# A change to a kernel

A Trainium2 kernel in raw Bass. Each change is traced through the code before it is run; then its result is given, and at the end why.

## The inputs

From the reference program:

~~~python
kernel_name = 'mk_decoder_postln_d1_seqx_r8_b52e7f'
~~~

The reference program's inputs, by name, type and shape:

~~~text
x: float32 [8, 256, 128]
ctx_1024: float32 [8, 256, 128]
L0_attn_Wq: float32 [128, 128]
L0_attn_bq: float32 [128]
L0_attn_Wk: float32 [128, 128]
L0_attn_bk: float32 [128]
L0_attn_Wv: float32 [128, 128]
L0_attn_bv: float32 [128]
L0_attn_Wo: float32 [128, 128]
L0_attn_bo: float32 [128]
L0_xattn_Wq: float32 [128, 128]
L0_xattn_bq: float32 [128]
L0_xattn_Wk: float32 [128, 128]
L0_xattn_bk: float32 [128]
L0_xattn_Wv: float32 [128, 128]
L0_xattn_bv: float32 [128]
L0_xattn_Wo: float32 [128, 128]
L0_xattn_bo: float32 [128]
L0_ffn_wqkv: float32 [2, 128, 1536]
L0_ffn_q_scale: float32 [2, 64]
L0_ffn_k_scale: float32 [2, 64]
L0_ffn_wo: float32 [2, 512, 128]
L0_ffn_ln_g: float32 [2, 128]
L0_ffn_ln_b: float32 [2, 128]
L0_ffn_w1: float32 [2, 128, 682]
L0_ffn_b1: float32 [2, 682]
L0_ffn_w2: float32 [2, 341, 128]
L0_ffn_b2: float32 [2, 128]
~~~

## The kernel

This version passes the check below. Parts that the changes do not touch are left out, as marked.

~~~python
from contextlib import ExitStack
import concourse.bass as bass
from concourse import mybir
F32 = mybir.dt.float32
F32R = mybir.dt.float32r
BF16 = mybir.dt.bfloat16
ALU = mybir.AluOpType
ACT = mybir.ActivationFunctionType
AX = mybir.AxisListType
P = 128
B = 8
T = 256
NT = T // P
H = 16
HD = 8
G = H // 4
EPS = 1e-5
STAGES = ("self", "cross", "ffn")
SM_SCALE = float(1.0 / (HD ** 0.5))
def ds(start, size):
    return bass.ds(start, size)
class Shared:
    pass
def apart(eng, sh):
    eng.sem_inc(sh.passed, 1)
class AttnMisc:
    FULL = ["xT", "oT1", "v", "mT1", "cT", "wo", "oT0", "mT0"]
    FIRST = {-1: ["xT", "v", "mT0"], 0: ["xT", "v", "mT1", "oT0", "mT0"],
             B - 1: ["oT1", "mT1", "cT", "wo", "oT0"], B: ["oT1", "cT", "wo"]}
    @classmethod
    def before(cls, step, use):
        if isinstance(step, int) and step in cls.FIRST:
            base = {-1: 0, 0: 3, B - 1: 8 * (B - 1), B: 8 * (B - 1) + 5}[step]
            return base + cls.FIRST[step].index(use)
        return step * 8 + cls.FULL.index(use)
def attention_stage(nc, sh, name, causal, dram, x_dram, ctx_dram):
# ... lines 37 to 39 left out
    with ctx:
        def sb(what, shape, dt=F32):
            return ctx.enter_context(nc.sbuf_tensor(f"{name}_{what}", shape, dt))
        def sem(what):
            return sh.stack.enter_context(nc.semaphore(f"{name}_{what}"))
# ... lines 45 to 56 left out
        xT = sb("xT", [P, 2, T])
        cT = sb("cT", [P, 2, T]) if cross else xT
        x_res = sb("x_res", [P, 2, NT, P])
        low = sb("low", [P, 2, T])
        qs = sb("qs", [P, 2, G, T], F32R)
        ks = sb("ks", [P, 2, G, T], F32R)
        qm = sb("qm", [P, 2, G, T], F32R)
        va = sb("va", [P, 2, NT, H, 32])
        probs = sb("probs", [P, 2, NT, 2, T])
        negmax = sb("negmax", [P, 2, NT, H])
        msp = sb("msp", [P, 2, NT, H, 32])
        o_sb = sb("o_sb", [P, 2, 2, T])
# ... lines 69 to 76 left out
        bank = sh.bank
        S, TB, O, PR, MISC = bank[0:2], bank[2:4], bank[4:6], bank[6], bank[7]
# ... lines 79 to 91 left out
        proj_out = sem("proj_out")
        s_done = sem("s_done")
        max_done = sem("max_done")
        mhi_ready = sem("mhi_ready")
        msp_ready = sem("msp_ready")
        st_done = sem("st_done")
        exp_done = sem("exp_done")
        pv_done = sem("pv_done")
        o_out = sem("o_out")
# ... lines 101 to 107 left out
        PARTS = (0, 1, 3, 4)
        before = AttnMisc.before
        def wait(eng, s, value):
            if not isinstance(value, int) or value > 0:
                eng.wait_ge(s, value)
        def misc_begin(eng, step, use):
            wait(eng, misc_free, before(step, use))
        def misc_filled(eng, step, use):
            eng.wait_ge(misc_done, before(step, use) + 1)
        def misc_read(eng, step, use):
            eng.wait_ge(misc_free, before(step, use) + 1)
        def steps(eng, body, last_step=True):
            body(-1, 0)
            body(0, 1)
            with eng.Fori(0, (B - 2) // 2) as i:
                body(i * 2 + 1, 0)
                body(i * 2 + 2, 1)
            body(B - 1, 0)
            body(B, 1)
        def has_front(step):
            return not isinstance(step, int) or step < B - 1
        def has_mid(step):
            return not isinstance(step, int) or 0 <= step < B
        def has_tail(step):
            return not isinstance(step, int) or step > 0
        block = ctx.enter_context(nc.Block())
# ... lines 134 to 141 left out
            def load(n, ring):
                if not (isinstance(n, int) and n < 2):
                    misc_read(eng, n - 3, "xT")
                    apart(eng, sh)
                    eng.wait_ge(res_ready, n - 1)
                    apart(eng, sh)
                if not cross:
                    eng.dma_start(x_in[:, ring, :, :], x_dram[:, ds(n * NT, NT), :]).then_inc(x_loaded[ring], 16)
                else:
                    eng.dma_start(c_in[:, ring, :, :], ctx_dram[:, ds(n * NT, NT), :]).then_inc(c_loaded[ring], 16)
# ... lines 152 to 159 left out
        def _(eng):
            eng.memset(va[:], 0.0).then_inc(prep_pool, 1)
            eng.wait_ge(prep_pool, 1)
            eng.memset(va[:, :, :, :, HD:HD + 1], 1.0).then_inc(prep_pool, 1)
            eng.memset(msp[:], 0.0).then_inc(prep_pool, 1)
            eng.wait_ge(loaded, 128)
# ... lines 166 to 186 left out
        def _(eng):
# ... lines 188 to 192 left out
            for n in range(2):
# ... lines 194 to 197 left out
                mm = eng.matmul(PR[:, n * 8 + G:n * 8 + G + 1],
                                selrow[0:1, n, :, :].rearrange("p j c -> p (j c)"), sh.one[0:1, 0:1],
                                start=True, stop=True)
            mm.then_inc(prep_pe, 1)
            eng.wait_ge(prep_dve, 2)
            eng.wait_ge(prep_pool, 3)
            def in_transposes(n, ring):
                misc_begin(eng, n - 1, "xT")
                if cross:
                    eng.wait_ge(x_copied, n + 1)
                half = n // 2 if isinstance(n, int) else (n - ring) // 2
                eng.wait_ge(c_loaded[ring], half * 16 + 16)
                for t in range(NT):
                    tr = eng.transpose(MISC[:, t * P:t * P + P], x_in[:, ring, t, :], sh.ident[:, :])
                if cross:
                    for t in range(NT):
                        tr = eng.transpose(MISC[:, T + t * P:T + t * P + P], c_in[:, ring, t, :], sh.ident[:, :])
                tr.then_inc(misc_done, 1)
            def project(n, ring, k):
                gp, which = k // 2, k % 2
                if k == 0:
                    misc_read(eng, n - 1, "xT")
                wait(eng, proj_out, n * 4 + k)
                src = xT if which == 0 else cT
                for gi in range(2):
                    mm = eng.matmul(PR[:, gi * T:gi * T + T],
                                    wS[:, which, 2 * gp + gi, :, :].rearrange("p j c -> p (j c)"),
                                    src[:, ring, :], start=True, stop=True)
                mm.then_inc(proj_done, 1)
            def scores(n, ring, u):
                gp, j = u // 4, u % 4
                if j == 0:
                    eng.wait_ge(proj_out, n * 4 + 2 * gp + 2)
                for t in range(NT):
                    wait(eng, max_done, n * 16 + 2 * u + t - 1)
                    for gi in range(2):
                        g = 2 * gp + gi
                        mm = eng.matmul(S[t][:, gi * T:gi * T + T], qs[32 * j:32 * j + 32, ring, g, t * P:t * P + P],
                                        ks[32 * j:32 * j + 32, ring, g, :], start=True, stop=not causal)
                        if causal:
                            mm = eng.matmul(S[t][:, gi * T + t * P:gi * T + t * P + P], sh.ident_b[:, :],
                                            sh.causal[:, :], start=False, stop=True)
                    mm.then_inc(s_done, 1)
            def scores_T(n, ring, u):
                gp, j = u // 4, u % 4
                if j == 0:
                    misc_read(eng, n if gp else n - 1, "mT1" if gp else "mT0")
                for t in range(NT):
                    wait(eng, exp_done, n * 16 + 2 * u + t - 1)
                    q0 = t * P if causal else 0
                    for gi in range(2):
                        g = 2 * gp + gi
                        mm = eng.matmul(TB[t][:, gi * T:gi * T + T],
                                        ks[32 * j:32 * j + 32, ring, g, t * P:t * P + P],
                                        qm[32 * j:32 * j + 32, ring, g, :], start=True, stop=not causal)
                        if causal:
                            mm = eng.matmul(TB[t][:, gi * T + q0:gi * T + q0 + P], sh.ident_b[:, :],
                                            sh.causal_T[:, :], start=False, stop=True)
                    mm.then_inc(st_done, 1)
            def values(n, ring, u):
                gp, j = u // 4, u % 4
                eng.wait_ge(exp_done, n * 16 + 2 * u + 2)
                if u == 0:
                    misc_read(eng, n - 1, "v")
                if j == 0:
                    wait(eng, o_out, n * 2 + gp - 1)
                for gi in range(2):
                    h = 4 * (2 * gp + gi) + j
                    for t in range(NT):
                        q0 = t * P if causal else 0
                        mm = eng.matmul(O[gp][32 * j:32 * j + 32, gi * T + q0:gi * T + T],
                                        va[:, ring, t, h, :], probs[:, u % 2, t, gi, q0:T],
                                        start=(t == 0), stop=(t == NT - 1))
                mm.then_inc(pv_done, 1)
            def max_transposes(step, n, ring, gp):
                use = f"mT{gp}"
                misc_begin(eng, step, use)
                eng.wait_ge(msp_ready, n * 2 + gp + 1)
                for gi in range(2):
                    for t in range(NT):
                        g = 2 * gp + gi
                        tr = eng.transpose(MISC[:, gi * T + t * P:gi * T + t * P + P],
                                           msp[:, ring, t, 4 * g:4 * g + 4, :].rearrange("p h c -> p (h c)"),
                                           sh.ident[:, :])
                tr.then_inc(misc_done, 1)
            def out_transposes(step, n, gp):
                misc_begin(eng, step, f"oT{gp}")
                eng.wait_ge(o_out, n * 2 + gp + 1)
                for t in range(NT):
                    for gi in range(2):
                        tr = eng.transpose(MISC[:, (t * 2 + gi) * P:(t * 2 + gi) * P + P],
                                           o_sb[:, gp, gi, t * P:t * P + P], sh.ident[:, :])
                tr.then_inc(misc_done, 1)
            def step(b, other):
                own = 1 - other
                for slot in range(8):
# ... lines 294 to 298 left out
                        if slot == 3:
                            max_transposes(b, b, own, 1)
                        scores_T(b, own, slot)
                    if has_tail(b) and slot == 0:
                        values(b - 1, other, 7)
                    if has_mid(b) and slot > 0:
                        values(b, own, slot - 1)
                    if has_front(b) and slot in PARTS:
                        project(b + 1, other, PARTS.index(slot))
                    if has_mid(b) and slot < 2:
                        scores(b, own, slot + 6)
                    if has_front(b) and slot >= 2:
                        scores(b + 1, other, slot - 2)
                    if has_tail(b):
                        if slot == 1:
                            out_transposes(b, b - 1, 1)
                        if slot == 4:
                            misc_begin(eng, b, "cT")
# ... lines 317 to 320 left out
                        if slot == 5:
                            misc_begin(eng, b, "wo")
                            for t in range(NT):
                                mm = eng.matmul(MISC[:, t * P:t * P + P], ctxT[:, t * P:t * P + P],
                                                wT[:, 3, :], start=True, stop=True)
                            mm.then_inc(misc_done, 1)
                    if has_front(b) and slot == 2:
                        misc_begin(eng, b, "v")
                        for t in range(NT):
                            mm = eng.matmul(MISC[:, t * P:t * P + P], cT[:, other, t * P:t * P + P],
                                            wT[:, 2, :], start=True, stop=True)
                        mm.then_inc(misc_done, 1)
                    if has_mid(b) and slot == 6:
                        out_transposes(b, b, 0)
            steps(eng, step)
        @block.scalar
        def _(eng):
            eng.preload_act_table_set("natural_log_exp_and_others")
            eng.wait_ge(prep_dve, 3)
            def exps(n, u):
                if u < 2:
                    wait(eng, pv_done, n * 8 + u - 1)
                else:
                    eng.wait_ge(pv_done, n * 8 + u - 1)
                for t in range(NT):
                    eng.wait_ge(st_done, n * 16 + 2 * u + t + 1)
                    q0 = t * P if causal else 0
                    eng.activation(probs[:, u % 2, t, :, q0:T],
                                   TB[t][:, :].rearrange("p (g q) -> p g q", g=2)[:, :, q0:T],
                                   ACT.Exp, scale=SM_SCALE).then_inc(exp_done, 1)
            def evac_out(n, gp):
                eng.wait_ge(pv_done, n * 8 + 4 * gp + 4)
                eng.activation(o_sb[:, gp, :, :].rearrange("p g q -> p (g q)"), O[gp][:, :],
                               ACT.Copy).then_inc(o_out, 1)
            def step(b, other):
                for slot in range(8):
                    if has_front(b) and slot == 0:
                        misc_filled(eng, b, "xT")
                        if cross:
                            eng.activation(cT[:, other, :], MISC[:, T:2 * T], ACT.Copy)
                        eng.activation(xT[:, other, :], MISC[:, 0:T], ACT.Copy).then_inc(misc_free, 1)
                    if has_mid(b):
                        exps(b, slot)
                    if has_tail(b) and slot == 0:
                        evac_out(b - 1, 1)
                    if has_mid(b) and slot == 4:
                        evac_out(b, 0)
                    if has_front(b) and slot in PARTS:
                        k = PARTS.index(slot)
# ... lines 370 to 377 left out
                    if has_tail(b):
# ... lines 379 to 381 left out
                        if slot == 6:
                            eng.wait_ge(mv_ready, b)
                            eng.activation(lnv[:, :], mv[:, :, 1], ACT.Ln, bias=sh.eps[:, 0:1]).then_inc(ln_ready, 1)
                            eng.wait_ge(ln_ready, b)
                            eng.activation(rstd[:, :], lnv[:, :], ACT.Exp, scale=-0.5).then_inc(rstd_ready, 1)
            steps(eng, step)
        @block.vector
        def _(eng):
# ... lines 390 to 416 left out
            def projected(n, ring, k):
                gp, which = k // 2, k % 2
                dst = qs if which == 0 else ks
                eng.wait_ge(low_ready, n * 4 + k + 1)
                for gi in range(2):
                    g = 2 * gp + gi
                    out = eng.scalar_tensor_tensor(out=dst[:, ring, g, :], in0=PR[:, gi * T:gi * T + T],
                                                   scalar=cols[:, which, g:g + 1], in1=low[:, gi, :],
                                                   op0=ALU.add, op1=ALU.subtract)
                out.then_inc(proj_out, 1)
            def maxima(n, ring, u):
                gp, j = u // 4, u % 4
                for t in range(NT):
                    nk = (t + 1) * P if causal else T
                    eng.wait_ge(s_done, n * 16 + 2 * u + t + 1)
                    h = 8 * gp + j
                    eng.tensor_reduce(negmax[:, ring, t, h:h + 5:4],
                                      S[t][:, :].rearrange("p (g k) -> p g k", g=2)[:, :, 0:nk],
                                      AX.X, ALU.max, negate=True).then_inc(max_done, 1)
            def spread_maxima(n, ring, gp):
                hs = slice(8 * gp, 8 * gp + 8)
                eng.wait_ge(max_done, n * 16 + 8 * gp + 8)
                eng.tensor_copy(msp[:, ring, :, hs, 0:1].bitcast(F32R),
                                negmax[:, ring, :, hs].rearrange("p t (h a) -> p t h a", a=1))\
                   .then_inc(mhi_ready, 1)
                eng.wait_ge(mhi_ready, n * 2 + gp + 1)
                eng.tensor_tensor(msp[:, ring, :, hs, 1], negmax[:, ring, :, hs], msp[:, ring, :, hs, 0],
                                  ALU.subtract).then_inc(msp_ready, 1)
            def less_maxima(step, ring, gp):
                misc_filled(eng, step, f"mT{gp}")
                eng.tensor_tensor(qm[:, ring, 2 * gp:2 * gp + 2, :].rearrange("p g q -> p (g q)"), MISC[:, :],
                                  qs[:, ring, 2 * gp:2 * gp + 2, :].rearrange("p g q -> p (g q)").bitcast(F32),
                                  ALU.add).then_inc(misc_free, 1)
            def normalize(step, n, gp):
                misc_filled(eng, step, f"oT{gp}")
                o4 = MISC[:, :].rearrange("p (t g j c) -> p t (g j) c", t=NT, g=2, j=4)
                eng.reciprocal(rden[:, gp, :, :, :].rearrange("p t g j -> p t (g j)"), o4[:, :, :, HD])\
                   .then_inc(rden_ready, 1)
                eng.wait_ge(rden_ready, n * 2 + gp + 1)
                for t in range(NT):
                    out = eng.tensor_tensor(
                        ctxn[:, t, gp * 64:gp * 64 + 64].rearrange("p (h c) -> p h c", c=HD),
                        o4[:, t, :, 0:HD],
                        rden[:, gp, t, :, :].rearrange("p g (j a) -> p (g j) a", a=1).broadcast_to([P, 8, HD]),
                        ALU.mult)
                    out.then_inc(ctx_ready, 1)
                eng.wait_ge(ctx_ready, n * 4 + gp * 2 + 2)
                eng.sem_inc(misc_free, 1)
            def step(b, other):
                own = 1 - other
                for slot in range(8):
# ... lines 468 to 479 left out
                        if slot == 5:
                            spread_maxima(b + 1, other, 0)
                    if has_tail(b):
                        if slot == 1:
                            normalize(b, b - 1, 1)
                        if slot == 5:
                            misc_filled(eng, b, "wo")
# ... lines 487 to 503 left out
                                                        mv[:, t, 0:1], rstd[:, t:t + 1],
                                                        ALU.subtract, ALU.mult)
                            out.then_inc(x_ready, 1)
                    if has_front(b) and slot == 2:
                        misc_filled(eng, b, "v")
                        for t in range(NT):
                            out = eng.tensor_tensor(va[:, other, t, :, 0:HD],
# ... lines 511 to 517 left out
L = 2
FH = 8
FD = 64
INNER = FH * FD
HID = 341
HIDS = [128, 128, HID - 256]
BAND = 192
NORM2 = 2.0 ** 20
START = 1
MIN_NORM2 = 1e-24
class FfnMisc:
    FULL = ["hT", "wo", "xT", "mean", "var"]
    PER_LAYER = 5 * B
    @classmethod
    def before(cls, layer, step, use):
        if isinstance(step, int) and (step <= 0 or step >= B - 1):
            base = {-1: 0, 0: 1, B - 1: 5 * (B - 1) - 3, B: 5 * (B - 1) + 1}[step]
            at = 0 if step <= 0 else cls.FULL.index(use) - 1
            assert at >= 0 and (use == "hT") == (step <= 0)
            return layer * cls.PER_LAYER + (base + at)
        return layer * cls.PER_LAYER + step * 5 + (cls.FULL.index(use) - 3)
def ffn_stage(nc, sh, dram):
    (wqkv_d, qscale_d, kscale_d, wo_d, lng_d, lnb_d, w1_d, b1_d, w2_d, b2_d, rot_d, band_d, band0_d) = dram
    ctx = ExitStack()
    with ctx:
        def sb(what, shape, dt=F32):
            return ctx.enter_context(nc.sbuf_tensor(f"ffn_{what}", shape, dt))
        def sem(what):
            return sh.stack.enter_context(nc.semaphore(f"ffn_{what}"))
# ... lines 547 to 554 left out
        wo = sb("wo", [P, 4, P])
# ... lines 556 to 566 left out
        sums = sb("sums", [P, 4, 2, T])
# ... lines 568 to 572 left out
        negmax = sb("negmax", [P, 2, FH, NT])
# ... lines 574 to 576 left out
        probs = sb("probs", [P, 2, P + T])
# ... lines 578 to 589 left out
        PR, NV, S, PT, OT, MISC = sh.bank[0], sh.bank[1], sh.bank[2:4], sh.bank[4], sh.bank[5:7], sh.bank[7]
# ... lines 591 to 609 left out
        s_done = sem("s_done")
        max_done = sem("max_done")
        exp_done = sem("exp_done")
# ... lines 613 to 616 left out
        pv_done = sem("pv_done")
        o_out = sem("o_out")
# ... lines 619 to 633 left out
            def _(eng):
                for count in counts:
                    eng.sem_inc(count, START)
        before = FfnMisc.before
        A_LOADS, F_LOADS = 14, 12
        NV_USES = 6
        def misc_begin(eng, l, step, use):
            eng.wait_ge(misc_free, START + before(l, step, use))
        def misc_filled(eng, l, step, use):
            eng.wait_ge(misc_done, START + before(l, step, use) + 1)
        def misc_read(eng, l, step, use):
            eng.wait_ge(misc_free, START + before(l, step, use) + 1)
        def steps(eng, l, body):
            body(l, -1, 0)
            body(l, 0, 1)
            with eng.Fori(0, (B - 2) // 2) as i:
                body(l, i * 2 + 1, 0)
                body(l, i * 2 + 2, 1)
            body(l, B - 1, 0)
            body(l, B, 1)
        def has_front(step):
            return not isinstance(step, int) or step < B - 1
        def has_mid(step):
            return not isinstance(step, int) or 0 <= step < B
        def has_tail(step):
            return not isinstance(step, int) or step > 0
        CHUNKS = {1: [0], 2: [1], 3: [2], 4: [3], 5: [4], 6: [5], 7: [6, 7]}
        NORMS = {3: 0, 5: 1, 7: 2}
# ... lines 662 to 668 left out
                def row(d):
                    return d[ds(l, 1), :].rearrange("a n -> (a n)")
                def column(d, a, b):
                    return d[ds(l, 1), a:b].rearrange("a n -> n a")
# ... lines 673 to 699 left out
        def _(eng):
# ... lines 701 to 708 left out
            with eng.Fori(0, L) as l:
# ... lines 710 to 719 left out
                def copy_in(n, ring):
                    if not (isinstance(n, int) and n < 2):
                        eng.wait_ge(proj_done, START + (l * B + n - 2) * 8 + 1)
                    apart(eng, sh)
                    eng.tensor_copy(x_in[:, ring, :, :], sh.x[:, ds(n * NT, NT), :]).then_inc(x_copied, 1)
                def add(n, c):
                    eng.wait_ge(turned_ready, START + (l * B + n) * 8 + c + 1)
                    eng.tensor_tensor(sums[:, c // 2, c % 2, :], turned[:, c % 2, 0, :], turned[:, c % 2, 1, :],
                                      ALU.add).then_inc(summed, 1)
                def scale(n, ring, i):
                    eng.wait_ge(inv_ready, START + (l * B + n) * 4 + i + 1)
                    eng.wait_ge(summed, START + (l * B + n) * 8 + 2 * i + 2)
                    eng.tensor_tensor(qk[:, ring, i, :, :].rearrange("p a t -> p (a t)"),
                                      sums[:, i, :, :].rearrange("p a t -> p (a t)"), inv[:, i % 2, :],
                                      ALU.mult).then_inc(qk_ready, 1)
# ... lines 735 to 760 left out
        def _(eng):
            eng.wait_ge(pool_set, 7)
            eng.wait_ge(const_set, 1)
            with eng.Fori(0, L) as l:
                eng.wait_ge(wa_in, (l + 1) * (16 * A_LOADS))
                eng.wait_ge(tables, (l + 1) * 6)
                def project(n, ring, c):
                    i, which = c // 2, c % 2
                    if c == 0:
                        misc_read(eng, l, n - 1, "hT")
                    eng.wait_ge(turned_ready, START + (l * B + n) * 8 + c)
                    at = which * INNER + i * P
                    eng.matmul(PR[:, 0:T], wqkv[:, at:at + P], hT[:, ring, :], start=True, stop=True)
                    eng.matmul(PR[:, T:2 * T],
                               wrot[:, at // FD:at // FD + 2, :, :].rearrange("p g s d -> p (g s d)"),
                               hT[:, ring, :], start=True, stop=True).then_inc(proj_done, 1)
                def norms(n, i, nth):
                    eng.wait_ge(squared, START + (l * B + n) * 8 + 2 * i + 2)
                    eng.wait_ge(nv_free, START + (l * B + n) * NV_USES + nth)
                    eng.matmul(NV[:, :], ones_head[:, :], squares[:, i % 2, :, :].rearrange("p a t -> p (a t)"),
                               start=True, stop=True).then_inc(nv_done, 1)
                def values_in(n, ring, t, nth):
                    eng.wait_ge(nv_free, START + (l * B + n) * NV_USES + nth)
                    eng.matmul(NV[:, :], hT[:, ring, t * P:t * P + P], wqkv[:, 2 * INNER:3 * INNER],
                               start=True, stop=True).then_inc(nv_done, 1)
                def scores(n, ring, h):
                    i, p = h // 2, 64 * (h % 2)
                    if h % 2 == 0:
                        eng.wait_ge(qk_ready, START + (l * B + n) * 4 + i + 1)
                    eng.wait_ge(exp_done, START + (l * B + n) * 8 + max(h - 1, 0))
                    bank = S[h % 2]
                    q, k = qk[p:p + 64, ring, i, 0, :], qk[p:p + 64, ring, i, 1, :]
                    eng.matmul(bank[:, 0:P], q[:, 0:P], k[:, 0:P], start=True, stop=False)
                    eng.matmul(bank[:, 0:P], sh.ident_b[:, :], band0[:, :], start=False, stop=True)
                    eng.matmul(bank[:, P:P + BAND], q[:, P:T], k[:, T - BAND:T], start=True, stop=False)
                    eng.matmul(bank[:, P:P + BAND], sh.ident_b[:, :], band[:, :], start=False,
                               stop=True).then_inc(s_done, 1)
                def prob_transposes(n, h):
                    eng.wait_ge(probs_ready, START + (l * B + n) * 8 + h + 1)
                    eng.wait_ge(pt_out, START + (l * B + n) * 8 + h)
                    for k in range(3):
                        tr = eng.transpose(PT[:, k * P:k * P + P], probs[:, h % 2, k * P:k * P + P], sh.ident[:, :])
                    tr.then_inc(pt_done, 1)
                def values(n, ring, h):
                    i, p = h // 2, 64 * (h % 2)
                    eng.wait_ge(pt_out, START + (l * B + n) * 8 + h + 1)
                    if h % 4 == 0:
                        eng.wait_ge(o_out, START + (l * B + n) * 2 + (h // 4 - 1 if h else 0))
                    out = OT[i // 2][p:p + 64, (i % 2) * T:(i % 2) * T + T]
                    eng.matmul(out, v[:, ring, 0, h * FD:h * FD + FD], probsT[:, h % 2, 0:T], start=True, stop=False)
                    eng.matmul(out[:, P:T], v[:, ring, 1, h * FD:h * FD + FD], probsT[:, h % 2, T:T + P],
                               start=False, stop=True).then_inc(pv_done, 1)
# ... lines 813 to 873 left out
                def up(m, place):
                    for j in range(3):
                        eng.wait_ge(hid_ready, START + (l * 4 + m) * 3)
                        for n in range(2):
                            at = n * HID + j * P
                            mm = eng.matmul(sh.bank[2 * j + n][0:HIDS[j], :], w1[:, at:at + HIDS[j]],
                                            hn[:, ds(m * (2 * T), 2 * T)], start=True, stop=True)
                        mm.then_inc(w1_done, 1)
                def down(m, place):
                    eng.wait_ge(hid_ready, START + (l * 4 + m) * 3 + 3)
                    eng.wait_ge(x_ready, START + l * 4 + m)
                    for t in range(4):
                        for j in range(3):
                            mm = eng.matmul(sh.bank[6 + place][:, t * P:t * P + P],
                                            hid[0:HIDS[j], place, j, t * P:t * P + P], w2[0:HIDS[j], j, :],
                                            start=(j == 0), stop=(j == 2))
                    mm.then_inc(w2_done, 1)
                up(0, 0)
                with eng.Fori(0, 1) as i:
# ... lines 893 to 900 left out
        def _(eng):
            eng.wait_ge(pool_set, 7)
            with eng.Fori(0, L) as l:
                eng.preload_act_table_set("natural_log_exp_and_others")
                def shifted(dst, out_sem):
                    eng.activation(dst[0:64, 0:T], MISC[0:64, 0:T], ACT.Copy)
                    eng.activation(dst[64:128, 1:T], MISC[64:128, 0:T - 1], ACT.Copy).then_inc(out_sem, 1)
                def inverses(n, i):
                    eng.wait_ge(clip_ready, START + (l * B + n) * 4 + i + 1)
                    eng.wait_ge(inv_ready, START + (l * B + n) * 4 + i)
                    eng.activation(logs[:, :], clipped[:, i % 2, :], ACT.Ln, scale=NORM2).then_inc(log_ready, 1)
                    eng.wait_ge(log_ready, START + (l * B + n) * 4 + i + 1)
                    eng.wait_ge(qk_ready, START + (l * B + n) * 4 + max(i - 1, 0))
                    eng.activation(inv[:, i % 2, :], logs[:, :], ACT.Exp, scale=-0.5).then_inc(inv_ready, 1)
                def exps(n, ring, h):
                    eng.wait_ge(max_done, START + (l * B + n) * 16 + 2 * h + 2)
                    eng.wait_ge(probs_ready, START + (l * B + n) * 8 + max(h - 1, 0))
                    for t in range(NT):
                        a, w = (0, P) if t == 0 else (P, BAND)
                        ex = eng.activation(raw[:, h % 2, a:a + w], S[h % 2][:, a:a + w], ACT.Exp,
                                            bias=negmax[:, ring, h, t:t + 1],
                                            accum_out=den[:, ring, h, t:t + 1])
                    ex.then_inc(exp_done, 1)
                def evac_out(n, half):
                    eng.wait_ge(pv_done, START + (l * B + n) * 8 + 4 * half + 4)
                    eng.activation(oT[:, 2 * half:2 * half + 2, :].rearrange("p c t -> p (c t)"), OT[half][:, :],
                                   ACT.Copy).then_inc(o_out, 1)
                def step(l, b, other):
                    own = 1 - other
                    for slot in range(8):
# ... lines 931 to 950 left out
                        if has_tail(b):
# ... lines 952 to 959 left out
                            if slot == 6:
# ... lines 961 to 963 left out
                                misc_read(eng, l, b, "var")
                                eng.activation(rstd[:, :], lnv[:, :], ACT.Exp, scale=-0.5).then_inc(rstd_ready, 1)
                steps(eng, l, step)
                eng.preload_act_table_set("gelu_and_others")
# ... lines 968 to 975 left out
        def _(eng):
# ... lines 977 to 980 left out
            with eng.Fori(0, L) as l:
                eng.wait_ge(tables, (l + 1) * 6)
                def turn(n, c):
                    i, which = c // 2, c % 2
                    N = l * B + n
                    eng.wait_ge(squared, START + N * 8 + c + 1)
                    eng.wait_ge(summed, START + N * 8 + max(c - 1, 0))
                    eng.tensor_tensor(turned[:, c % 2, :, :].rearrange("p a t -> p (a t)"), PR[:, :],
                                      rot[:, which, :, :].rearrange("p a t -> p (a t)"),
                                      ALU.mult).then_inc(turned_ready, 1)
                def clip(n, i, nth):
                    N = l * B + n
                    eng.wait_ge(nv_done, START + N * NV_USES + nth + 1)
                    eng.wait_ge(log_ready, START + N * 4 + max(i - 1, 0))
                    eng.tensor_scalar(clipped[:, i % 2, :], NV[:, :], MIN_NORM2, None, ALU.max)\
                       .then_inc(clip_ready, 1)
                    eng.wait_ge(clip_ready, START + N * 4 + i + 1)
                    eng.sem_inc(nv_free, 1)
                def maxima(n, ring, h):
                    eng.wait_ge(s_done, START + (l * B + n) * 8 + h + 1)
                    for t in range(NT):
                        a, w = (0, P) if t == 0 else (P, BAND)
                        eng.tensor_reduce(negmax[:, ring, h, t:t + 1], S[h % 2][:, a:a + w], AX.X, ALU.max,
                                          negate=True).then_inc(max_done, 1)
                def normalize(n, ring, h):
                    N = l * B + n
                    eng.wait_ge(exp_done, START + N * 8 + h + 1)
                    eng.reciprocal(rden[:, ring, h, :], den[:, ring, h, :]).then_inc(rden_ready, 1)
                    eng.wait_ge(rden_ready, START + N * 8 + h + 1)
                    eng.wait_ge(pt_done, START + N * 8 + max(h - 1, 0))
                    eng.tensor_scalar(probs[:, h % 2, 0:P], raw[:, h % 2, 0:P], rden[:, ring, h, 0:1], None,
                                      ALU.mult)
                    eng.tensor_scalar(probs[:, h % 2, P + 64:P + T], raw[:, h % 2, P:P + BAND],
                                      rden[:, ring, h, 1:2], None, ALU.mult).then_inc(probs_ready, 1)
                def evac_T(n, h):
                    eng.wait_ge(pt_done, START + (l * B + n) * 8 + h + 1)
                    eng.tensor_copy(probsT[:, h % 2, :], PT[:, 0:P + T]).then_inc(pt_out, 1)
# ... lines 1018 to 1060 left out
                with eng.Fori(0, 2) as i:
                    for place in range(2):
                        M = l * 4 + i * 2 + place
# ... lines 1064 to 1071 left out
                        xs = sh.x[:, ds((i * 2 + place) * 4, 4), :].rearrange("p a c -> p (a c)")
                        eng.tensor_tensor(xs, xs, sh.bank[6 + place][:, :], ALU.add).then_inc(x_ready, 1)
            eng.wait_ge(x_ready, START + 8)
def final_stage(nc, sh, out_d):
    ctx = ExitStack()
    with ctx:
        def sb(what, shape, dt=F32):
            return ctx.enter_context(nc.sbuf_tensor(f"last_{what}", shape, dt))
        def sem(what):
            return sh.stack.enter_context(nc.semaphore(f"last_{what}"))
        N = B * NT
# ... lines 1083 to 1108 left out
        def _(eng):
            eng.preload_act_table_set("natural_log_exp_and_others")
            eng.wait_ge(aggregated, N)
            eng.activation(lnv[:, :], mv[:, :, 1], ACT.Ln, bias=sh.eps[:, 0:1]).then_inc(logged, 1)
            eng.wait_ge(logged, 1)
            eng.activation(rstd[:, :], lnv[:, :], ACT.Exp, scale=-0.5).then_inc(rooted, 1)
        @block.sync
        def _(eng):
            for q in range(4):
                a, b = q * N // 4, (q + 1) * N // 4
                eng.wait_ge(scaled, b)
                eng.dma_start(out_d[:, a:b, :], out[:, a:b, :]).then_inc(stored, 16)
            eng.wait_ge(stored, 64)
def build(nc, args, out):
# ... lines 1123 to 1125 left out
    sh = Shared()
    stack = ExitStack()
    sh.stack = stack
    with stack:
        def sb(name, shape, dt=F32):
            return stack.enter_context(nc.sbuf_tensor(name, shape, dt))
        sh.x = sb("x_all", [P, B * NT, P])
        sh.x0 = sb("x0", [P, B * NT, P])
        sh.ident = sb("ident", [P, P])
        sh.ident_b = sb("ident_b", [P, P], BF16)
        sh.causal = sb("causal", [P, P], BF16)
        sh.causal_T = sb("causal_T", [P, P], BF16)
        sh.one = sb("one", [1, 1])
        sh.eps = sb("eps", [P, 1])
        cm = sb("causal_raw", [P, 2, P])
        sh.bank = [stack.enter_context(nc.psum_tensor(f"bank{i}", [P, 512], F32)) for i in range(8)]
        const_loaded = stack.enter_context(nc.semaphore("const_loaded"))
        const_ready = stack.enter_context(nc.semaphore("const_ready"))
        sh.passed = stack.enter_context(nc.semaphore("passed"))
        stored = stack.enter_context(nc.semaphore("stored"))
        with nc.Block() as block:
            @block.sync
            def _(eng):
                eng.dma_start(sh.ident[:, :], args["c_ident"]).then_inc(const_loaded, 16)
                eng.dma_start(cm[:, 0, :], args["c_causal"]).then_inc(const_loaded, 16)
                eng.dma_start(cm[:, 1, :], args["c_causal_T"]).then_inc(const_loaded, 16)
            @block.vector
            def _(eng):
                eng.memset(sh.one[:, :], 1.0)
                eng.memset(sh.eps[:, :], EPS)
                eng.wait_ge(const_loaded, 48)
                eng.tensor_copy(sh.ident_b[:, :], sh.ident[:, :])
                eng.tensor_copy(sh.causal[:, :], cm[:, 0, :])
                eng.tensor_copy(sh.causal_T[:, :], cm[:, 1, :]).then_inc(const_ready, 1)
        for name, causal, cd in (("self", True, None), ("cross", False, ctx_d)):
            if name not in STAGES:
                continue
# ... lines 1163 to 1165 left out
        if "ffn" in STAGES:
            kept = stack.enter_context(nc.semaphore("kept"))
# ... lines 1168 to 1170 left out
                    def _(eng):
                        eng.dma_start(sh.x[:, :, :], x_d).then_inc(const_loaded, 16)
                        eng.wait_ge(const_loaded, 64)
            with nc.Block() as block:
                @block.gpsimd
                def _(eng):
                    eng.tensor_scalar(sh.x0[:, :, :], sh.x[:, :, :], 1.0, None, ALU.mult).then_inc(kept, 1)
                    eng.wait_ge(kept, 1)
# ... lines 1179 to 1185 left out
            def _(eng):
                eng.dma_start(out_d, sh.x[:, :, :]).then_inc(stored, 16)
                eng.wait_ge(stored, 16)
NEG = -1e30
def host_constants(np):
    i = np.arange(P)
    causal = np.where(i[None, :] <= i[:, None], 0, NEG).astype(np.float32)
# ... lines 1193 to 1202 left out
    scale = np.power(base[None, :], power[:, None]).astype(np.float32)
    scale = np.concatenate([scale, scale], axis=-1)
# ... lines 1205 to 1215 left out
def kernel(**inputs):
# ... lines 1217 to 1221 left out
    for name, a in list(inputs.items()) + list(host_constants(np).items()):
        a = np.ascontiguousarray(a)
        arrays[f"in_{name}_dram"] = a
        args[name] = nc.dram_tensor(f"in_{name}_dram", a.shape, mybir.dt.from_np(a.dtype), kind="ExternalInput").ap()
    out = nc.dram_tensor("out_0_dram", (B, T, P), F32, kind="ExternalOutput").ap()
# ... lines 1227 to 1230 left out
~~~

## The check

Each version is built for the chip and then run in the instruction-level simulator with its race detector on. The run must end, and the outputs must be finite and agree with the reference within bounds. A version can fail by a data race, a semaphore race, a deadlock, NaN or inf, wrong values, a read of memory that it has not written, or a refusal by the build. The simulator fills memory that was never written with NaN and refuses most reads of bytes that still belong to an earlier tile. The race detector takes semaphore waits and drains, with what follows from them, as order. Queue order serves between TensorE's matmuls and transposes, except in the row-tile case below; on another engine it does not order a compute instruction's write after an earlier compute instruction's read, whatever the distance. It also counts as data races, when nothing orders them, two engines on one PSUM bank and 32-partition quadrant, reads included; two matmuls from different row tiles of one tiling mode into one bank and quadrant; and two Pool instructions in which different Q7 cores both read or both write the same 16 partitions, the cores being counted from each operand's start partition. A wait on an engine's compute instruction covers its earlier compute instructions. Most reads of SBUF or PSUM bytes last written under another tensor's name are refused, padding included.

## Change 1, to the kernel above

~~~diff
--- before.py
+++ after.py
@@ -24,7 +24,7 @@
 def apart(eng, sh):
     eng.sem_inc(sh.passed, 1)
 class AttnMisc:
-    FULL = ["xT", "oT1", "v", "mT1", "cT", "wo", "oT0", "mT0"]
+    FULL = ["xT", "v", "oT1", "mT1", "cT", "wo", "oT0", "mT0"]
     FIRST = {-1: ["xT", "v", "mT0"], 0: ["xT", "v", "mT1", "oT0", "mT0"],
              B - 1: ["oT1", "mT1", "cT", "wo", "oT0"], B: ["oT1", "cT", "wo"]}
     @classmethod
@@ -62,7 +62,7 @@
         ks = sb("ks", [P, 2, G, T], F32R)
         qm = sb("qm", [P, 2, G, T], F32R)
         va = sb("va", [P, 2, NT, H, 32])
-        probs = sb("probs", [P, 2, NT, 2, T])
+        probs = sb("probs", [P, 4, 2, 2, T])
         negmax = sb("negmax", [P, 2, NT, H])
         msp = sb("msp", [P, 2, NT, H, 32])
         o_sb = sb("o_sb", [P, 2, 2, T])
@@ -225,48 +225,51 @@
                                     src[:, ring, :], start=True, stop=True)
                 mm.then_inc(proj_done, 1)
             def scores(n, ring, u):
-                gp, j = u // 4, u % 4
-                if j == 0:
+                gp, jp, t = u // 4, u % 4 // 2, u % 2
+                if u % 4 == 0:
                     eng.wait_ge(proj_out, n * 4 + 2 * gp + 2)
+                wait(eng, max_done, n * 8 + u)
+                for gi in range(2):
+                    for jj in range(2):
+                        p = 32 * (2 * jp + jj)
+                        mm = eng.matmul(S[jj][:, gi * T:gi * T + T],
+                                        qs[p:p + 32, ring, 2 * gp + gi, t * P:t * P + P],
+                                        ks[p:p + 32, ring, 2 * gp + gi, :], start=True, stop=not causal)
+                    if causal:
+                        for bank in S:
+                            mm = eng.matmul(bank[:, gi * T + t * P:gi * T + t * P + P], sh.ident_b[:, :],
+                                            sh.causal[:, :], start=False, stop=True)
+                mm.then_inc(s_done, 1)
+            def scores_T(n, ring, u):
+                gp, jp, t = u // 4, u % 4 // 2, u % 2
+                if u % 4 == 0:
+                    misc_read(eng, n if u else n - 1, "mT1" if u else "mT0")
+                wait(eng, exp_done, n * 8 + u)
+                for gi in range(2):
+                    for jj in range(2):
+                        p = 32 * (2 * jp + jj)
+                        mm = eng.matmul(TB[jj][:, gi * T:gi * T + T],
+                                        ks[p:p + 32, ring, 2 * gp + gi, t * P:t * P + P],
+                                        qm[p:p + 32, ring, 2 * gp + gi, :], start=True, stop=not causal)
+                    if causal:
+                        for bank in TB:
+                            mm = eng.matmul(bank[:, gi * T + t * P:gi * T + t * P + P], sh.ident_b[:, :],
+                                            sh.causal_T[:, :], start=False, stop=True)
+                mm.then_inc(st_done, 1)
+            def values(n, ring, w):
+                gp, jp, gi = w // 4, w % 4 // 2, w % 2
+                eng.wait_ge(exp_done, n * 8 + 2 * (w // 2) + 2)
+                if w == 0:
+                    misc_read(eng, n - 1, "v")
+                if w % 4 == 0:
+                    wait(eng, o_out, n * 2 + gp - 1)
                 for t in range(NT):
-                    wait(eng, max_done, n * 16 + 2 * u + t - 1)
-                    for gi in range(2):
-                        g = 2 * gp + gi
-                        mm = eng.matmul(S[t][:, gi * T:gi * T + T], qs[32 * j:32 * j + 32, ring, g, t * P:t * P + P],
-                                        ks[32 * j:32 * j + 32, ring, g, :], start=True, stop=not causal)
-                        if causal:
-                            mm = eng.matmul(S[t][:, gi * T + t * P:gi * T + t * P + P], sh.ident_b[:, :],
-                                            sh.causal[:, :], start=False, stop=True)
-                    mm.then_inc(s_done, 1)
-            def scores_T(n, ring, u):
-                gp, j = u // 4, u % 4
-                if j == 0:
-                    misc_read(eng, n if gp else n - 1, "mT1" if gp else "mT0")
-                for t in range(NT):
-                    wait(eng, exp_done, n * 16 + 2 * u + t - 1)
                     q0 = t * P if causal else 0
-                    for gi in range(2):
-                        g = 2 * gp + gi
-                        mm = eng.matmul(TB[t][:, gi * T:gi * T + T],
-                                        ks[32 * j:32 * j + 32, ring, g, t * P:t * P + P],
-                                        qm[32 * j:32 * j + 32, ring, g, :], start=True, stop=not causal)
-                        if causal:
-                            mm = eng.matmul(TB[t][:, gi * T + q0:gi * T + q0 + P], sh.ident_b[:, :],
-                                            sh.causal_T[:, :], start=False, stop=True)
-                    mm.then_inc(st_done, 1)
-            def values(n, ring, u):
-                gp, j = u // 4, u % 4
-                eng.wait_ge(exp_done, n * 16 + 2 * u + 2)
-                if u == 0:
-                    misc_read(eng, n - 1, "v")
-                if j == 0:
-                    wait(eng, o_out, n * 2 + gp - 1)
-                for gi in range(2):
-                    h = 4 * (2 * gp + gi) + j
-                    for t in range(NT):
-                        q0 = t * P if causal else 0
+                    for jj in range(2):
+                        j = 2 * jp + jj
                         mm = eng.matmul(O[gp][32 * j:32 * j + 32, gi * T + q0:gi * T + T],
-                                        va[:, ring, t, h, :], probs[:, u % 2, t, gi, q0:T],
+                                        va[:, ring, t, 4 * (2 * gp + gi) + j, :],
+                                        probs[:, (2 * (w // 2) + t) % 4, jj, gi, q0:T],
                                         start=(t == 0), stop=(t == NT - 1))
                 mm.then_inc(pv_done, 1)
             def max_transposes(step, n, ring, gp):
@@ -299,10 +302,10 @@
                         if slot == 3:
                             max_transposes(b, b, own, 1)
                         scores_T(b, own, slot)
-                    if has_tail(b) and slot == 0:
-                        values(b - 1, other, 7)
-                    if has_mid(b) and slot > 0:
-                        values(b, own, slot - 1)
+                    if has_tail(b) and slot < 2:
+                        values(b - 1, other, slot + 6)
+                    if has_mid(b) and slot >= 2:
+                        values(b, own, slot - 2)
                     if has_front(b) and slot in PARTS:
                         project(b + 1, other, PARTS.index(slot))
                     if has_mid(b) and slot < 2:
@@ -310,7 +313,7 @@
                     if has_front(b) and slot >= 2:
                         scores(b + 1, other, slot - 2)
                     if has_tail(b):
-                        if slot == 1:
+                        if slot == 2:
                             out_transposes(b, b - 1, 1)
                         if slot == 4:
                             misc_begin(eng, b, "cT")
@@ -324,7 +327,7 @@
                                 mm = eng.matmul(MISC[:, t * P:t * P + P], ctxT[:, t * P:t * P + P],
                                                 wT[:, 3, :], start=True, stop=True)
                             mm.then_inc(misc_done, 1)
-                    if has_front(b) and slot == 2:
+                    if has_front(b) and slot == 1:
                         misc_begin(eng, b, "v")
                         for t in range(NT):
                             mm = eng.matmul(MISC[:, t * P:t * P + P], cT[:, other, t * P:t * P + P],
@@ -338,16 +341,12 @@
             eng.preload_act_table_set("natural_log_exp_and_others")
             eng.wait_ge(prep_dve, 3)
             def exps(n, u):
-                if u < 2:
-                    wait(eng, pv_done, n * 8 + u - 1)
-                else:
-                    eng.wait_ge(pv_done, n * 8 + u - 1)
-                for t in range(NT):
-                    eng.wait_ge(st_done, n * 16 + 2 * u + t + 1)
-                    q0 = t * P if causal else 0
-                    eng.activation(probs[:, u % 2, t, :, q0:T],
-                                   TB[t][:, :].rearrange("p (g q) -> p g q", g=2)[:, :, q0:T],
-                                   ACT.Exp, scale=SM_SCALE).then_inc(exp_done, 1)
+                wait(eng, pv_done, n * 8 + 2 * (u // 2) - 2)
+                eng.wait_ge(st_done, n * 8 + u + 1)
+                q0 = (u % 2) * P if causal else 0
+                eng.activation(probs[:, u % 4, :, :, q0:T],
+                               sh.banks[1][:, :].rearrange("p (b a q) -> p b a q", b=2, a=2)[:, :, :, q0:T],
+                               ACT.Exp, scale=SM_SCALE).then_inc(exp_done, 1)
             def evac_out(n, gp):
                 eng.wait_ge(pv_done, n * 8 + 4 * gp + 4)
                 eng.activation(o_sb[:, gp, :, :].rearrange("p g q -> p (g q)"), O[gp][:, :],
@@ -361,9 +360,9 @@
                         eng.activation(xT[:, other, :], MISC[:, 0:T], ACT.Copy).then_inc(misc_free, 1)
                     if has_mid(b):
                         exps(b, slot)
-                    if has_tail(b) and slot == 0:
+                    if has_tail(b) and slot == 1:
                         evac_out(b - 1, 1)
-                    if has_mid(b) and slot == 4:
+                    if has_mid(b) and slot == 5:
                         evac_out(b, 0)
                     if has_front(b) and slot in PARTS:
                         k = PARTS.index(slot)
@@ -425,17 +424,16 @@
                                                    op0=ALU.add, op1=ALU.subtract)
                 out.then_inc(proj_out, 1)
             def maxima(n, ring, u):
-                gp, j = u // 4, u % 4
-                for t in range(NT):
-                    nk = (t + 1) * P if causal else T
-                    eng.wait_ge(s_done, n * 16 + 2 * u + t + 1)
-                    h = 8 * gp + j
-                    eng.tensor_reduce(negmax[:, ring, t, h:h + 5:4],
-                                      S[t][:, :].rearrange("p (g k) -> p g k", g=2)[:, :, 0:nk],
-                                      AX.X, ALU.max, negate=True).then_inc(max_done, 1)
+                gp, jp, t = u // 4, u % 4 // 2, u % 2
+                nk = (t + 1) * P if causal else T
+                eng.wait_ge(s_done, n * 8 + u + 1)
+                eng.tensor_reduce(negmax[:, ring, t, 8 * gp:8 * gp + 8]
+                                  .rearrange("p (a c b) -> p c b a", c=2, b=2)[:, jp, :, :],
+                                  sh.banks[0][:, :].rearrange("p (b a k) -> p b a k", b=2, a=2)[:, :, :, 0:nk],
+                                  AX.X, ALU.max, negate=True).then_inc(max_done, 1)
             def spread_maxima(n, ring, gp):
                 hs = slice(8 * gp, 8 * gp + 8)
-                eng.wait_ge(max_done, n * 16 + 8 * gp + 8)
+                eng.wait_ge(max_done, n * 8 + 4 * gp + 4)
                 eng.tensor_copy(msp[:, ring, :, hs, 0:1].bitcast(F32R),
                                 negmax[:, ring, :, hs].rearrange("p t (h a) -> p t h a", a=1))\
                    .then_inc(mhi_ready, 1)
@@ -480,7 +478,7 @@
                         if slot == 5:
                             spread_maxima(b + 1, other, 0)
                     if has_tail(b):
-                        if slot == 1:
+                        if slot == 2:
                             normalize(b, b - 1, 1)
                         if slot == 5:
                             misc_filled(eng, b, "wo")
@@ -504,7 +502,7 @@
                                                         mv[:, t, 0:1], rstd[:, t:t + 1],
                                                         ALU.subtract, ALU.mult)
                             out.then_inc(x_ready, 1)
-                    if has_front(b) and slot == 2:
+                    if has_front(b) and slot == 1:
                         misc_filled(eng, b, "v")
                         for t in range(NT):
                             out = eng.tensor_tensor(va[:, other, t, :, 0:HD],
@@ -1138,7 +1136,8 @@
         sh.one = sb("one", [1, 1])
         sh.eps = sb("eps", [P, 1])
         cm = sb("causal_raw", [P, 2, P])
-        sh.bank = [stack.enter_context(nc.psum_tensor(f"bank{i}", [P, 512], F32)) for i in range(8)]
+        sh.banks = [stack.enter_context(nc.psum_tensor(f"banks{i}", [P, 2 * 512], F32)) for i in range(4)]
+        sh.bank = [sh.banks[i // 2][:, (i % 2) * 512:(i % 2) * 512 + 512] for i in range(8)]
         const_loaded = stack.enter_context(nc.semaphore("const_loaded"))
         const_ready = stack.enter_context(nc.semaphore("const_ready"))
         sh.passed = stack.enter_context(nc.semaphore("passed"))
~~~

### Trace

1. The hunks in order:
   - `FULL`: "v" moves before "oT1".
   - `probs`: becomes [P,4,2,2,T].
   - `scores`, `scores_T`: one unit is (gp, jp, t), two row tiles into two banks, one increment of `s_done`/`st_done`.
   - `values`: one unit is (gp, jp, gi), with new `exp_done` counts.
   - PE slots: values lag two slots, oT1 moves to slot 2, v to slot 1.
   - `exps`: one activation over `sh.banks[1]`.
   - `evac_out`: moves to slots 1 and 5.
   - `maxima`, `spread_maxima`: one reduce over `sh.banks[0]`, new counts.
   - DVE: normalize gp 1 moves to slot 2, v to slot 1.
   - PSUM: four two-bank tensors, `sh.bank` becomes slices of them.

2. PSUM tensors. Four times 1024 fp32 is 4 x 4 KiB, the whole 16 KiB. `bank[i]` starts at column 0 or 512 of its pair, so each slice is one 2 KiB bank. S is banks[0], TB is banks[1], O is banks[2], PR and MISC are banks[3]. No matmul crosses column 512 of a slice. ACT and DVE reads now span two banks; the Trainium skill (Advanced Engine Details and Errata) says trn2 allows several PSUM banks to be read by one instruction. Names are shared by all stages, so no bytes change owner.

3. Do two row tiles meet in one bank in `scores`? For u=0, jp=0: rows 0 go to S[0], rows 32 to S[1]; gi=1 repeats the same pairing in columns 256 to 511. u=1 uses the same rows. u=2 uses rows 64 into S[0], a different row tile, but `wait(eng, max_done, n * 8 + u)` asks for 2 maxima, and maxima 1 waited for `s_done` 2, set by the last matmul of u=1. From n=0, u=7 to n=1, u=0 the wait is 8. `scores_T` has the same pattern with `exp_done`. Closed by those waits.

4. Accumulation with the causal mask. For gi=0, S[0] gets start=True, S[1] gets start=True, then each bank gets its mask at `gi * T + t * P` with start=False. Only then does gi=1 start again and clear the bank's bits, when gi=0 is finished. By the Trainium skill's PSUM page only bits are cleared, so gi=0's data stays. The last `mm` increments once, after everything in the unit.

5. Does `maxima` map heads rightly? The head in a half is 4*gi + 2*jp + jj. The rearrange `(a c b)` with c=2, b=2 gives 4a + 2c + b, so a=gi, c=jp, b=jj. Output is [P, b, a], input [P, b, a, k], where b is the bank and a the 256-column half. They agree. For t=0 causal, nk=128 reads only written columns. Three free dimensions reduce along the innermost. Eight increments per n; gp 0 needs 8n+4, which `spread_maxima` uses.

6. `exps` and `probs`. The input view is (b a q) with b=jj, a=gi; the output slot is u%4. `values` reads slot (2*(w//2)+t)%4: w=5 (gp=1, jp=0, gi=1) gives 4+t mod 4 = t, and u=4+t gives t. Index order jj, gi matches. For t=1 causal, q0=128 both for writer and reader. Growth is 8 KiB per partition; the printed buffers are far below 208 KiB.

7. Is a `probs` slot overwritten too early? exps u=4 overwrites slot 0, read by w=0 and 1 and written for u=0. It waits `pv_done` 8n+2, exactly these. u=6 waits 8n+4, covering w=2,3. At n=1, u=0 waits 6, covering w=4,5 of n=0; u=2 waits 8. The general count 8n+2*(u//2)-2 holds, and nonpositive values occur only at n=0, u<4, on unused slots.

8. Do PE and ACT lock? At slot 2, PE runs scores_T(2), needing exp_done 8b+2, and then values(0), needing the same count. exps(2) needs pv_done 8b, and w=6,7 of b-1 ran in slots 0 and 1. exps(4) needs w=1, at PE slot 3. exps(6) needs w=3, at slot 5. ACT's evac_out(b,0) at slot 5 needs w=3, issued at PE slot 5 after scores_T(5), which only needs exps(4). evac_out(b-1,1) at slot 1 needs w=7 at PE slot 1. No cycle among these.

9. The O banks. Each unit writes quadrants 2jp and 2jp+1; start at t=0 clears only its own quadrant, and the two gi halves run one after the other. w=0 waits o_out 2n-1, the evacuation of (n-1, 0); w=4 waits 2n. `out_transposes` gp 0 at slot 6 follows evacuation at slot 5, and gp 1 at slot 2 follows slot 1. o_sb[1] is rewritten only after w=7, which follows the earlier transposes on PE.

10. MISC order. PE order in the printed slots: v slot 1, oT1 slot 2, mT1 slot 3, cT 4, wo 5, oT0 6; xT and mT0 calls sit in left-out lines. `FULL` now says the same. Step -1 has 3 uses, step 0 has 5, so step 1 begins at 8; the unchanged `FIRST` lists already lack one of v and oT1, or have v before mT1. Step 7 begins at 56 and step 8 at 61.

11. DVE order for MISC: lines 468 to 479 are left out. v at slot 1 precedes normalize at slot 2. mT1 formerly had to follow the v evacuation at slot 2, and normalize now stands before that place, so less_maxima for mT1 still comes later. v also stands after the former normalize place, hence after the older mT0.

12. Does the earlier v overwrite `va` while values still read it? DVE writes va[:, other] at slot 1, and values(b-1, other, 7) reads that ring at PE slot 1. On PE the v matmuls are issued after it in that slot, and `misc_filled(eng, b, "v")` waits on the last of them, which covers the earlier PE instructions. Closed. cT is ready because project k=0 at slot 0 already waited `misc_read` for xT.

13. Single-buffered S: scores(7) needs maxima(6) entire, formerly its first half. Nothing stood between the two halves on DVE, and both depend only on scores(6), so no new cycle forms.

14. No fault was found. The riskiest access is the `va` write at slot 1, closed by `misc_filled(eng, b, "v")`; next is the two-bank read, closed by `exp_done` and `max_done`. Remaining doubt lies in left-out slot lines. The forecast is that the check passes.

Verdict before the run: it passes the check (chance of passing: 86 in 100).

### Result

The version passed the check.

## Why change 1 passed

A near version failed with a data race:

~~~text
PsumBankConflict: PSUM bank conflict (core 0): PE WRITE(banks0) and the earlier PE WRITE(banks0) both use PSUM bank 0, partitions 0-31, and nothing orders them: the earlier instruction is PE instruction #21 and engine PE is only synchronized with PE instructions through #20. PSUM collision: two Tensor Engine matmuls from different row tiles (stationary operands at SBUF partitions 0 and 64, tiling mode 32x128) write the same PSUM bank quadrant (partitions 0-127 and 0-127) without ordering. The PE array runs different row tiles of one tiling mode concurrently; on trn2 this is NRT error 1004 (PSUM_COLLISION) at 4 or more fp32 columns per matmul and silently wrong sums at 1-2 columns.
[cut]
~~~

From that version to this one (the hunks that bear on the fault; 12 others are left out):

~~~diff
--- before.py
+++ after.py
@@ -226,43 +226,50 @@
                 mm.then_inc(proj_done, 1)
             def scores(n, ring, u):
-                g, t = u // 2, u % 2
+                gp, jp, t = u // 4, u % 4 // 2, u % 2
                 if u % 4 == 0:
-                    eng.wait_ge(proj_out, n * 4 + u // 2 + 2)
+                    eng.wait_ge(proj_out, n * 4 + 2 * gp + 2)
                 wait(eng, max_done, n * 8 + u)
-                for j in range(4):
-                    mm = eng.matmul(S[j % 2][:, (j // 2) * T:(j // 2) * T + T],
-                                    qs[32 * j:32 * j + 32, ring, g, t * P:t * P + P],
-                                    ks[32 * j:32 * j + 32, ring, g, :], start=True, stop=not causal)
-                if causal:
-                    for bank in S:
-                        mm = eng.matmul(bank[:, :].rearrange("p (a k) -> p a k", a=2)[:, :, t * P:t * P + P],
-                                        sh.ident_b[:, :], sh.causal[:, :, :], start=False, stop=True)
+                for gi in range(2):
+                    for jj in range(2):
+                        p = 32 * (2 * jp + jj)
+                        mm = eng.matmul(S[jj][:, gi * T:gi * T + T],
+                                        qs[p:p + 32, ring, 2 * gp + gi, t * P:t * P + P],
+                                        ks[p:p + 32, ring, 2 * gp + gi, :], start=True, stop=not causal)
+                    if causal:
+                        for bank in S:
+                            mm = eng.matmul(bank[:, gi * T + t * P:gi * T + t * P + P], sh.ident_b[:, :],
+                                            sh.causal[:, :], start=False, stop=True)
                 mm.then_inc(s_done, 1)
             def scores_T(n, ring, u):
-                g, t = u // 2, u % 2
+                gp, jp, t = u // 4, u % 4 // 2, u % 2
                 if u % 4 == 0:
                     misc_read(eng, n if u else n - 1, "mT1" if u else "mT0")
                 wait(eng, exp_done, n * 8 + u)
-                for j in range(4):
-                    mm = eng.matmul(TB[j % 2][:, (j // 2) * T:(j // 2) * T + T],
-                                    ks[32 * j:32 * j + 32, ring, g, t * P:t * P + P],
-                                    qm[32 * j:32 * j + 32, ring, g, :], start=True, stop=not causal)
-                if causal:
-                    for bank in TB:
-                        mm = eng.matmul(bank[:, :].rearrange("p (a q) -> p a q", a=2)[:, :, t * P:t * P + P],
-                                        sh.ident_b[:, :], sh.causal_T[:, :, :], start=False, stop=True)
+                for gi in range(2):
+                    for jj in range(2):
+                        p = 32 * (2 * jp + jj)
+                        mm = eng.matmul(TB[jj][:, gi * T:gi * T + T],
+                                        ks[p:p + 32, ring, 2 * gp + gi, t * P:t * P + P],
+                                        qm[p:p + 32, ring, 2 * gp + gi, :], start=True, stop=not causal)
+                    if causal:
+                        for bank in TB:
+                            mm = eng.matmul(bank[:, gi * T + t * P:gi * T + t * P + P], sh.ident_b[:, :],
+                                            sh.causal_T[:, :], start=False, stop=True)
                 mm.then_inc(st_done, 1)
-            def values(n, ring, u):
-                g, t = u // 2, u % 2
-                eng.wait_ge(exp_done, n * 8 + u + 1)
-                if u == 0:
+            def values(n, ring, w):
+                gp, jp, gi = w // 4, w % 4 // 2, w % 2
+                eng.wait_ge(exp_done, n * 8 + 2 * (w // 2) + 2)
+                if w == 0:
                     misc_read(eng, n - 1, "v")
-                if u % 4 == 0:
-                    wait(eng, o_out, n * 2 + u // 4 - 1)
-                q0 = t * P if causal else 0
-                for j in range(4):
-                    mm = eng.matmul(O[g // 2][32 * j:32 * j + 32, (g % 2) * T + q0:(g % 2) * T + T],
-                                    va[:, ring, t, 4 * g + j, :], probs[:, u % 2, j % 2, j // 2, q0:T],
-                                    start=(t == 0), stop=(t == NT - 1))
+                if w % 4 == 0:
+                    wait(eng, o_out, n * 2 + gp - 1)
+                for t in range(NT):
+                    q0 = t * P if causal else 0
+                    for jj in range(2):
+                        j = 2 * jp + jj
+                        mm = eng.matmul(O[gp][32 * j:32 * j + 32, gi * T + q0:gi * T + T],
+                                        va[:, ring, t, 4 * (2 * gp + gi) + j, :],
+                                        probs[:, (2 * (w // 2) + t) % 4, jj, gi, q0:T],
+                                        start=(t == 0), stop=(t == NT - 1))
                 mm.then_inc(pv_done, 1)
             def max_transposes(step, n, ring, gp):
~~~

The easiest place to break was the choice of row tile and PSUM bank in `scores` and `scores_T`. Each 32-partition slice of `qs` or `ks` is its own row tile. The check and the Trainium skill's PSUM page agree that TensorE queue order does not separate two row tiles of one tiling mode writing one bank and quadrant.

The passing version keeps one 32-row tile per bank inside a unit; the mask matmul with `sh.ident_b` takes all 128 rows, which is another tiling mode. `p = 32 * (2 * jp + jj)` has a fixed `jp`, and `S[jj]` or `TB[jj]` follows `jj`, so both `gi` halves of a bank come from the same rows. `jp` changes only between units, behind `wait(eng, max_done, n * 8 + u)` or `wait(eng, exp_done, n * 8 + u)`. At u=2 the first needs two maxima, and the second of these waited for `s_done` 2, the end of unit 1.

The near version looped `for j in range(4)` into `S[j % 2]`, so j=0 and j=2, at partitions 0 and 64, both wrote `S[0]` with no wait between them. The message names exactly those partitions, `banks0`, bank 0 and mode 32x128, with the earlier write at PE #21 and order only through #20. The pair is likely j=0 and j=2 of one `scores` unit. Disjoint columns do not help, since the conflict goes by bank and quadrant.

The trace in hindsight. Step 3 decided it: it pairs rows 0 with S[0] and rows 32 with S[1], then closes the change of `jp` by the `max_done` wait, which is the risk the near version ran into. No step's conclusion proves false. Step 13 is loose: the old scores(7) needed only the first half of maxima(6) for t=0, but for t=1 it already waited for 16n+14, all of it. Recounted: `probs` grows from 8 to 16 KiB; w=5 reads slot t; exps u=4 waits 8n+2; the bases are 8, 56 and 61. Steps 10 and 11 rest partly on left-out lines, the xT and mT0 calls and the DVE slots; the pass settles that doubt for the simulator. Step 14 ranks the `va` write as riskiest, while the near run points to step 3's place.

To carry over. When score matmuls are regrouped over PSUM banks, list for each bank and quadrant the SBUF start partitions of the stationary operands between two waits. Two different row tiles of one tiling mode there conflict on trn2, even in disjoint columns and in queue order.
